# A change to a kernel

A Trainium2 kernel in raw Bass. Each change is traced through the code before it is run; then its result is given, and at the end why.

## The inputs

From the reference program:

~~~python
kernel_name = 'mk_gnn_preln_d1_gnn_r64_c80b62'
~~~

The reference program's inputs, by name, type and shape:

~~~text
x: float32 [50000, 128]
src: int32 [12500]
dst: int32 [12500]
edge_attr_3: float32 [12500, 3]
edge_attr_32: float32 [12500, 32]
edge_attr_5: float32 [12500, 5]
L0_gnn_w_rs: float32 [32, 128]
L0_gnn_w_rp: float32 [32, 128]
L0_gnn_w_rd: float32 [32, 128]
L0_gnn_w_pp: float32 [128, 256]
L0_gnn_w_pd: float32 [128, 256]
L0_gnn_res_w1: float32 [5, 128, 128]
L0_gnn_res_b1: float32 [5, 128]
L0_gnn_res_w2: float32 [5, 128, 128]
L0_gnn_res_b2: float32 [5, 128]
L0_gnn_res_wout: float32 [5, 128, 128]
~~~

## The kernel

This version passes the check below. Parts that the changes do not touch are left out, as marked.

~~~python
import concourse.bass as bass
from concourse import mybir
from contextlib import ExitStack
class Step:
    def __init__(self, i, c, unroll, total):
        if isinstance(i, int):
            i, c = 0, i * unroll + c
        self.i, self.c, self.unroll, self.total = i, c, unroll, total
        self.peeled = isinstance(i, int)
        self.part = self.done = self.place = None
    def live(self, lag=0):
        return not self.peeled or 0 <= self.c - lag < self.total
    def has(self, lag):
        return not self.peeled or self.c - lag >= 0
    def n(self, lag=0):
        return self.i * self.unroll + (self.c - lag)
    def slot(self, lag=0):
        return (self.c - lag) % self.unroll
    def uses(self, lag=0):
        return self.i + (self.c - lag) // self.unroll + 1
def alone(eng, passed):
    eng.sem_inc(passed, 1)
def run_steps(eng, body, unroll, total, first, last_lag, ahead, parts=(), beside=None):
# ... lines 24 to 28 left out
    for n, count in enumerate([*parts, left] if left else parts):
        if beside:
            beside.before(n)
        with eng.Fori(begin, begin + count) as i:
            for c in range(unroll):
                step = Step(i, c, unroll, total)
                step.part, step.done, step.place = n, i - begin, c
# ... lines 36 to 39 left out
class Beside:
    def __init__(self, passes, picks, before, during=None):
        self.passes, self.picks, self.before, self.during = passes, picks, before, during
    def __call__(self, k, j):
        if k.part in self.passes and j < self.picks[k.place]:
            self.during(k, j)
def gnn_kernel(nc, x, src, dst, attr3, attr32, attr5, w_rs, w_rp, w_rd, w_pp, w_pd,
# ... lines 47 to 51 left out
    P = 128
    N, F = x.shape
    E = src.shape[0]
    NRBF, NP3, ND5, NMLP = attr32.shape[1], attr3.shape[1], attr5.shape[1], w1.shape[0]
    EPS = 1e-5
    TB = 4
    BLOCK = TB * P
    NB = -(-N // BLOCK)
# ... lines 60 to 62 left out
    T = SORT_ITERATIONS * PER
    SORT_PARTS = [1, SORT_ITERATIONS - 1, 1, SORT_ITERATIONS]
    BURST = PER
    FULL_P = E // T
    assert T <= 256
    REST = E - FULL_P * T
    V = 5
# ... lines 70 to 77 stand in the diff
    LOW = 256
    xb_view = lambda row, dram: dram[row, :].rearrange("(p t) f -> p t f", t=TB)
    ctx = ExitStack()
    with ctx:
        def sb(name, shape, dt=fp32):
            return ctx.enter_context(nc.sbuf_tensor(name, shape, dt))
        def sem(name):
            return ctx.enter_context(nc.semaphore(name))
        by_low = nc.dram_tensor("edges_by_low", [P * T, W], fp32, kind="Internal").ap()
        by_src = nc.dram_tensor("edges_by_src", [SRC_ROWS, W], fp32, kind="Internal").ap()
        ysum = nc.dram_tensor("node_sums", [N + P, F], fp32, kind="Internal").ap()
        ident = sb("ident", [P, P])
        ident_h = sb("ident_h", [P, P], bf16)
        before_h = sb("before_h", [P, P], bf16)
        ones_h = sb("ones_h", [P, P], bf16)
        digits_h = sb("digits_h", [P, LOW], bf16)
        column = sb("column", [P, LOW])
# ... lines 95 to 105 stand in the diff
        b1_sb = sb("b1_sb", [P, NMLP])
        b2_sb = sb("b2_sb", [P, NMLP])
        wr_sb = sb("wr_sb", [KT, 3, F])
        wpp_sb = sb("wpp_sb", [P, 2 * F])
        wpd_sb = sb("wpd_sb", [P, 2 * F])
        zeros = sb("zeros", [P, 4 * F])
        psum = [ctx.enter_context(nc.psum_tensor(f"bank{i}", [P, 512], fp32)) for i in range(8)]
        xin = sb("xin", [P, 4, TB, F])
        yin = sb("yin", [P, 4, TB, F])
        xn = sb("xn", [P, 4, TB, F])
# ... lines 116 to 119 left out
        hT = sb("hT", [P, 4, BLOCK])
        s1 = sb("s1", [P, 4, BLOCK])
        s2 = sb("s2", [P, 4, BLOCK])
        h2 = sb("h2", [P, 4, BLOCK])
        s3 = sb("s3", [P, 4, BLOCK])
        rowout = sb("rowout", [P, 4, TB, F])
# ... lines 126 to 130 left out
        pay = psb("pay", [P, T, W])
        st_src = psb("st_src", [P, T], i32)
        st_dst = psb("st_dst", [P, T], i32)
        st3 = psb("st3", [P, T, NP3])
        st5 = psb("st5", [P, T, ND5])
        st32 = psb("st32", [P, T, NRBF])
# ... lines 137 to 146 left out
        leaving = psb("leaving", [P, PER, W])
        padrow = psb("padrow", [P, 3, W])
        leadrow = psb("leadrow", [1, W])
        s_w = psem("weights_in")
# ... lines 151 to 154 left out
        s_pay = psem("payload_made")
# ... lines 156 to 170 left out
        at = P * T + 1
# ... lines 172 to 178 left out
        def load_parts(dram, tile, eng, s, per):
            n = 0
            cut = FULL_P // 16 * 16
            flat = dram.rearrange("e c -> (e c)") if len(dram.shape) == 2 else dram
            for lo, hi, size in ((0, cut, T), (cut, FULL_P, T), (FULL_P, FULL_P + 1, REST)):
                if hi > lo and size:
                    first = lo * T * per
                    eng.dma_start(tile[lo:hi, 0:size * per],
                                  flat[first:first + (hi - lo) * size * per].rearrange("(p c) -> p c", p=hi - lo)).then_inc(s, 16)
# ... lines 188 to 190 left out
        with nc.Block() as block:
            @block.sync
            def _(sp):
                sp.dma_start(w1_sb[:, :, :], w1.rearrange("m k n -> k m n")).then_inc(s_w, 16)
                sp.dma_start(w2_sb[:, :, :], w2.rearrange("m k n -> k m n")).then_inc(s_w, 16)
                sp.dma_start(wo_sb[:, :, :], wout.rearrange("m k n -> k m n")).then_inc(s_w, 16)
                for m in range(NMLP):
                    sp.dma_start(b1_sb[:, m:m + 1], b1[m:m + 1, :].rearrange("o k -> k o")).then_inc(s_w, 16)
                    sp.dma_start(b2_sb[:, m:m + 1], b2[m:m + 1, :].rearrange("o k -> k o")).then_inc(s_w, 16)
                sp.dma_start(wpp_sb[:, :], w_pp).then_inc(s_w, 16)
                sp.dma_start(wpd_sb[:, :], w_pd).then_inc(s_w, 16)
                sp.wait_ge(s_staged, 1)
# ... lines 203 to 217 stand in the diff
                nc.gpsimd.memset(st_dst[:, :], 0)
                nc.gpsimd.memset(st3[:, :, :], 0.0)
                nc.gpsimd.memset(st5[:, :, :], 0.0)
                nc.gpsimd.memset(st32[:, :, :], 0.0)
                nc.gpsimd.memset(zeros[:, :], 0.0)
                nc.gpsimd.memset(padrow[:, :, :], 0.0)
                nc.gpsimd.memset(leadrow[:, :], 0.0)
                nc.gpsimd.memset(wr_sb[:, :, :], 0.0).then_inc(s_cst, 1)
# ... lines 226 to 230 left out
                nc.gpsimd.iota(part[:, :], [[0, 1]], base=0, channel_multiplier=1,
                               allow_small_or_imprecise_dtypes=True)
                nc.gpsimd.memset(neghalf[:, :], -0.5)
                nc.gpsimd.memset(ones_h[:, :], 1.0).then_inc(s_cst, 1)
                nc.gpsimd.memset(onehot[:, T:T + 1, :], 0.0)
                nc.gpsimd.memset(pay[:, :, :], 0.0).then_inc(s_cst, 1)
            @block.vector
            def _(dve):
# ... lines 239 to 241 left out
                    ins.then_inc(s_dve, 1)
                    dve.wait_ge(s_dve, n_chain[0])
                dve.wait_ge(s_cst, 2)
                nc.vector.tensor_copy(digits_h[:, :], column[:, :])
                nc.vector.tensor_scalar(ident_h[:, :], column[:, 0:P], part[:, 0:1], None, ALU.is_equal)
# ... lines 247 to 262 stand in the diff
                self.passes = {0: (0, 0), 1: (0, 1), 3: (1, 0)}
                self.n_chain = 0
                self.sync = Beside(self.passes, PICKS, self.sync_before)
                self.gpsimd = Beside(self.passes, PICKS, self.gpsimd_before, self.gpsimd_during)
                self.scalar = Beside(self.passes, PICKS, self.scalar_before, self.scalar_during)
                self.vector = Beside(self.passes, PICKS, self.vector_before, self.vector_during)
                self.tensor = Beside(self.passes, PICKS, self.tensor_before, self.tensor_during)
            def at(self, k, j):
                n, done = self.passes[k.part]
                return n, k.done + done, sum(PICKS[:k.place]) + j
            def sync_before(self, part):
                if part == 3:
                    for s in s_scat:
                        nc.sync.wait_ge(s, 16 * SORT_ITERATIONS)
                    nc.sync.dma_start(pay[:, :, :], by_low.rearrange("(p t) w -> p t w", t=T)).then_inc(s_back, 16)
            def scalar_before(self, part):
                if part == 0:
                    act = nc.scalar
                    act.wait_ge(s_cst, 3)
# ... lines 282 to 288 stand in the diff
            def scalar_during(self, k, j):
                n, i, slot = self.at(k, j)
                act = nc.scalar
                if k.part:
                    act.wait_ge(s_scat[slot], (i + n * SORT_ITERATIONS) * 16)
                nc.scalar.copy(leaving[:, slot, :], pay[:, i * PER + slot, :]).then_inc(s_leave, 1)
            def gpsimd_before(self, part):
                if part == 3:
                    nc.gpsimd.wait_ge(s_init, 16 * (2 + len(groups)))
            def gpsimd_during(self, k, j):
# ... lines 299 to 301 left out
                alone(nc.gpsimd, s_alone)
                nc.gpsimd.wait_ge(s_leave, t + (n * T + 1))
                alone(nc.gpsimd, s_alone)
# ... lines 305 to 314 left out
                nc.vector.wait_ge(s_dig, self.n_chain)
            def vector_before(self, part):
                if part not in (0, 3):
                    return
                n, dve = self.passes[part][0], nc.vector
# ... lines 320 to 326 stand in the diff
                else:
                    dve.wait_ge(s_back, 16)
                    self.link(nc.vector.tensor_single_scalar(digit_i[:, :], pay[:, :, 0].bitcast(i32), LOW.bit_length() - 1,
                                                        op=ALU.arith_shift_right))
                self.link(nc.vector.tensor_copy(digit_f[:, :], digit_i[:, :]))
                with dve.Fori(0, T // BURST) as i:
                    for c in range(BURST):
                        t = i * BURST + c
                        last = nc.vector.tensor_scalar(onehot[:, t, :], digits_h[:, :], digit_f[:, bass.ds(t, 1)], None, ALU.is_equal)
                    last.then_inc(s_oh, 1)
# ... lines 337 to 340 left out
                self.link(nc.vector.tensor_tensor_scan(upto[:, :], total[:, :], zeros[:, 0:LOW], 0.0, ALU.add, ALU.add))
                nc.vector.tensor_tensor(base[:, :], upto[:, :], total[:, :], ALU.subtract).then_inc(s_base, 1)
            def vector_during(self, k, j):
# ... lines 344 to 347 left out
                nc.vector.scalar_tensor_tensor(
                    out=picked[:, q, :], in0=psum[4 + q][:, 0:LOW], scalar=1.0, in1=onehot[:, t, :],
                    op0=ALU.mult, op1=ALU.mult, accum_out=rank_f[:, q:q + 1]).then_inc(s_pick, 1)
            def ranks(self, k, j):
                if k.part not in self.passes or j >= PICKS[k.place]:
# ... lines 353 to 356 left out
                if k.part:
                    dve.wait_ge(s_scat[slot], (i + n * SORT_ITERATIONS) * 16)
                nc.vector.tensor_scalar(rank_i[:, slot:slot + 1], rank_f[:, q:q + 1], float(n), None, ALU.add).then_inc(s_rank, 1)
            def tensor_before(self, part):
                if part not in (0, 3):
                    return
                n, pe = self.passes[part][0], nc.tensor
# ... lines 364 to 374 left out
                for t in range(T - BURST, T):
                    last = count(t, False)
                last.then_inc(s_cnt, 1)
                pe.wait_ge(s_counts, n + 1)
                for bank, lhsT in ((4, before_h), (5, before_h), (6, ones_h)):
                    last = nc.tensor.matmul(psum[bank][:, 0:LOW], lhsT[:, :], counts_h[:, :], start=True, **start)
                last.then_inc(s_cnt, 1)
                pe.wait_ge(s_base, n + 1)
                nc.tensor.matmul(psum[4][:, 0:LOW], ident[:, :], base[:, :], start=False, **start).then_inc(s_seed, 1)
                nc.tensor.matmul(psum[5][:, 0:LOW], ident[:, :], base[:, :], start=False, **start)
# ... lines 385 to 393 left out
        def rows_of(k):
            def at(lag):
                if k.peeled and k.c - lag == NB - 1:
                    return bass.ds(N - BLOCK, BLOCK)
                return bass.ds(k.n(lag) * BLOCK, BLOCK)
            return at
        def node_phase(final, sort=None):
# ... lines 401 to 404 left out
            with ExitStack() as own:
# ... lines 406 to 411 left out
                xT_done, hT_done, s1_done, a_done, s2_done = (psem(s) for s in ("xT_done", "hT_done", "s1_done", "a_done", "s2_done"))
                b_done, h2_done, s3_done, o_done, row_done = (psem(s) for s in ("b_done", "h2_done", "s3_done", "o_done", "row_done"))
                passed = psem("waits_passed")
                def steps(eng, body, between=None):
                    run_steps(eng, body, 4, NB, LAG + 4, LAG, AHEAD, SORT_PARTS if sort else [], between)
                with nc.Block() as block:
# ... lines 418 to 427 left out
                    def _(sp):
                        def load_x(k, lag):
                            if k.live(lag):
                                at, s = rows_of(k)(lag), k.slot(lag)
                                if k.has(lag + 4):
                                    sp.wait_ge(row_done if final else norm_done, k.n(lag + 3))
                                    alone(sp, passed)
                                sp.dma_start(xin[:, s, :, :], xb_view(at, x)).then_inc(x_in[s], 16)
                        def load_y(k, lag):
                            if k.live(lag):
                                at, s = rows_of(k)(lag), k.slot(lag)
                                if k.has(lag + 4):
                                    sp.wait_ge(xT_done, k.n(lag + 3))
                                    alone(sp, passed)
                                sp.dma_start(yin[:, s, :, :], xb_view(at, ysum)).then_inc(y_in[s], 16)
# ... lines 443 to 455 left out
                        for b in range(max(NB - 4, 0), NB):
                            sp.wait_ge(stored[b % 4], 16 * (b // 4 + 1))
                    if not final:
                        @block.gpsimd
                        def _(pool):
                            def body(k):
                                sort.gpsimd(k, 0)
                                sort.gpsimd(k, 1)
                                if k.live(-3):
# ... lines 465 to 469 left out
                                    nc.gpsimd.tensor_tensor(rstd[:, s, :], ve[:, s, :], neghalf[:, :], ALU.pow).then_inc(rstd_done, 1)
# ... lines 471 to 476 left out
                    def _(dve):
                        def stats_of(k, lag):
                            if k.live(lag):
                                s = k.slot(lag)
                                dve.wait_ge(x_in[s], k.uses(lag) * 16)
                                for j in range(TB):
                                    last = nc.vector.bn_stats(stats[:, s, j, :], xin[:, s, j, :])
                                last.then_inc(st_done, 1)
                        def aggregate(k, lag):
                            if k.live(lag):
# ... lines 487 to 489 left out
                                for j in range(TB):
                                    last = nc.vector.bn_aggr(mv[:, s, j, :], stats[:, s, j, :])
                                last.then_inc(mv_done, 1)
                        def normalise(k, lag):
                            if k.live(lag):
                                s = k.slot(lag)
                                dve.wait_ge(rstd_done, k.n(lag - 1))
                                for j in range(TB):
                                    last = nc.vector.tensor_scalar(xn[:, s, j, :], xin[:, s, j, :], mv[:, s, j, 0:1],
                                                                   rstd[:, s, j:j + 1], ALU.subtract, ALU.mult)
                                last.then_inc(norm_done, 1)
                        def body(k):
# ... lines 502 to 507 left out
                            if final and k.live():
                                dve.wait_ge(xT_done, k.n(-1))
                                if k.has(4):
                                    dve.wait_ge(s1_done, k.n(3))
                                nc.vector.tensor_copy(hT[:, s, :], psum[0][:, :]).then_inc(hT_done, 1)
# ... lines 513 to 519 left out
                            if k.live(2):
                                q = k.slot(2)
                                dve.wait_ge(b_done, k.n(1))
                                dve.wait_ge(hT_done, k.n(1))
# ... lines 524 to 542 left out
                    def _(act):
                        def relu(k):
                            if k.live():
                                s = k.slot()
                                act.wait_ge(xT_done, k.n(-1))
                                if k.has(4):
                                    act.wait_ge(h2_done, k.n(3))
                                nc.scalar.activation(hT[:, s, :], psum[0][:, :], ACT.Relu).then_inc(hT_done, 1)
                        def silu1(k):
                            if k.live():
                                s = k.slot()
                                act.wait_ge(hT_done, k.n(-1))
                                if k.has(4):
                                    act.wait_ge(a_done, k.n(3))
                                nc.scalar.activation(s1[:, s, :], hT[:, s, :], ACT.Silu).then_inc(s1_done, 1)
# ... lines 558 to 571 left out
                        def rows_out(k):
                            if k.live(LAG):
# ... lines 574 to 577 left out
                                nc.scalar.copy(rowout[:, s, :, :].rearrange("p t f -> p (t f)"), psum[3][:, :]).then_inc(row_done, 1)
# ... lines 579 to 597 left out
                    def _(pe):
                        def body(k):
                            if k.live():
# ... lines 601 to 605 left out
                                if k.has(1):
                                    pe.wait_ge(hT_done, k.n(0))
                                for j in range(TB):
                                    last = nc.tensor.transpose(psum[0][:, j * P:(j + 1) * P], (yin if final else xn)[:, s, j, :], ident[:, :])
                                last.then_inc(xT_done, 1)
                            if sort:
                                beside(k, 0)
                            if k.live(1):
                                s = k.slot(1)
                                pe.wait_ge(s1_done, k.n(0))
                                if k.has(2):
# ... lines 617 to 620 left out
                            if k.live(2):
                                s = k.slot(2)
                                pe.wait_ge(s2_done, k.n(1))
                                if k.has(3):
                                    pe.wait_ge(h2_done, k.n(2))
                                nc.tensor.matmul(psum[2][:, :], w2_sb[:, m, :], s2[:, s, :], start=True, stop=True).then_inc(b_done, 1)
                            if k.live(3):
                                s = k.slot(3)
                                pe.wait_ge(s3_done, k.n(2))
                                if k.has(4):
                                    pe.wait_ge(row_done, k.n(3))
                                for j in range(TB):
                                    last = nc.tensor.matmul(psum[3][:, j * P:(j + 1) * P], s3[:, s, j * P:(j + 1) * P], wo_sb[:, m, :],
                                                            start=True, stop=True)
                                last.then_inc(o_done, 1)
# ... lines 636 to 641 left out
        edge_phase(nc, locals())
        node_phase(True)
def edge_phase(nc, env):
    fp32, i32 = mybir.dt.float32, mybir.dt.int32
    ALU = mybir.AluOpType
# ... lines 647 to 660 stand in the diff
    srcf = sb("srcf", [P, U, TB])
    nxtf = sb("nxtf", [P, U, TB])
    ends = sb("ends", [P, U, TB])
# ... lines 664 to 678 stand in the diff
    SRC_T, GRAM, S_CARRY = BANK_SEG[:, 0:P], BANK_SEG[:, P:3 * P], BANK_SEG[0:V, 3 * P:4 * P]
    BANK_T, BANK_U = BANK_TU[:, 0:2 * F], BANK_TU[:, 3 * F:4 * F]
    def tiles(dram_rows):
        return dram_rows.rearrange("(t r) w -> r t w", r=R)
    with ExitStack() as own:
        def sem(nm):
            return own.enter_context(nc.semaphore("e_" + nm))
        nxt_clear = sem("nxt_cleared")
        rows_in = [sem(f"edge_rows_in{i}") for i in range(U)]
        x_in = [sem(f"gathered{i}") for i in range(U)]
# ... lines 689 to 699 stand in the diff
        def steps(eng, body):
            run_steps(eng, body, U, G, U + 1, 2, 1)
        def nm(k, lag, m, plus=0):
            return k.n(lag) * 3 + (m + plus)
        def nt(k, j, plus=0):
            return k.n(1) * TB + (j + plus)
# ... lines 706 to 709 left out
        with nc.Block() as block:
            @block.sync
            def _(sp):
                sp.wait_ge(nxt_clear, 1)
                def load(k, lag):
# ... lines 715 to 717 left out
                    if k.has(lag + U):
                        sp.wait_ge(c_done, k.n(lag + U - 1) * TB)
                        alone(sp, passed)
                        sp.wait_ge(row_done, k.n(lag + U - 1))
                        alone(sp, passed)
                        sp.wait_ge(x_in[s], k.uses(lag + U) * 64)
                        alone(sp, passed)
                    start = k.n(lag) * (TB * R)
                    sp.dma_start(er[V:P, s, :, :], tiles(by_src[bass.ds(start + 1, TB * R), :])).then_inc(rows_in[s], 16)
                    sp.dma_start(er[0:V, s, :, :], tiles(by_src[bass.ds(start, TB * R), :])[0].partition_broadcast(V)).then_inc(rows_in[s], 16)
                    with nc.allow_non_contiguous_dma(reason="one word of each row"):
                        sp.dma_start(nxt[V:P, s, :], tiles(by_src[bass.ds(start + 2, TB * R), 0:1])[:, :, 0].bitcast(i32),
                                     allow_slow_non_contiguous=True).then_inc(rows_in[s], 16)
                def body(k):
                    if k.peeled and k.c == 0:
                        load(k, 0)
                    load(k, -1)
                steps(sp, body)
# ... lines 736 to 752 stand in the diff
                def scale(k, lag):
                    if k.live(lag):
                        s = k.slot(lag)
                        pool.wait_ge(mv_done, k.n(lag - 1))
                        alone(pool, passed)
                        nc.gpsimd.tensor_scalar(ve[:, s, :], mv[:, s, :, 1], EPS, None, ALU.add).then_inc(ve_done, 1)
                        pool.wait_ge(ve_done, k.n(lag - 1))
                        nc.gpsimd.tensor_tensor(rstd[:, s, :], ve[:, s, :], neghalf[:, :], ALU.pow).then_inc(rstd_done, 1)
                def add_row(k, j):
                    if previous(k, j):
                        b, s = (j - 1) % TB, k.slot(1 if j else 2)
                        pool.wait_ge(u_done, nt(k, j))
                        if not first_tile(k, j, 2):
                            pool.wait_ge(added[(j - 2) % TB], (k.n(0) if j > 1 else k.n(1)) * 16)
                        alone(pool, passed)
                        nc.gpsimd.indirect_dma_start(
                            out=ysum, out_offset=bass.IndirectOffsetOnAxis(ap=row_i[:, s, b:b + 1], axis=0),
# ... lines 770 to 786 stand in the diff
                            s = k.slot(1)
                            pool.wait_ge(prod_done, nt(k, j, 1))
                            if not first_tile(k, j, 2):
                                pool.wait_ge(u_ps, nt(k, j, -1))
                            nc.gpsimd.tensor_tensor(allsum[:, j % 2, 0, :], prod[:, j % 2, 0, :], prod[:, j % 2, 1, :], ALU.add).then_inc(sum1_done, 1)
# ... lines 792 to 798 stand in the diff
                    pool.wait_ge(added[j], 16 * G)
            @block.vector
            def _(dve):
                def indices(k, lag):
                    if not k.live(lag):
# ... lines 804 to 807 left out
                    if k.has(lag + U):
                        dve.wait_ge(seg_ps, k.n(lag + U - 1) * TB)
                        dve.wait_ge(added[TB - 1], k.n(lag + U - 1) * 16)
                    nc.vector.tensor_copy(srcf[:, s, :], er[:, s, :, 0].bitcast(i32))
# ... lines 812 to 814 left out
                    nc.vector.tensor_scalar(row_f[:, s, :], srcf[:, s, :], trash[:, 0:1], is_real[:, 0:1], ALU.subtract, ALU.mult).then_inc(idx_a, 1)
                    dve.wait_ge(idx_a, n)
                    nc.vector.tensor_tensor(nxtf[:, s, :], row_f[:, s, :], ends[:, s, :], ALU.mult).then_inc(idx_b, 1)
                    dve.wait_ge(idx_b, n)
                    nc.vector.tensor_scalar(row_i[:, s, :], nxtf[:, s, :], trash[:, 0:1], None, ALU.add).then_inc(row_done, 1)
                def stats_of(k, lag):
                    if k.live(lag):
                        s = k.slot(lag)
                        dve.wait_ge(x_in[s], k.uses(lag) * 64)
                        for j in range(TB):
                            last = nc.vector.bn_stats(stats[:, s, j, :], xg[:, s, j, :])
                        last.then_inc(st_done, 1)
                        dve.wait_ge(st_done, k.n(lag - 1))
                        alone(dve, passed)
                        for j in range(TB):
                            last = nc.vector.bn_aggr(mv[:, s, j, :], stats[:, s, j, :])
                        last.then_inc(mv_done, 1)
                def normalise(k, lag):
                    if k.live(lag):
                        s = k.slot(lag)
                        dve.wait_ge(rstd_done, k.n(lag - 1))
                        if k.has(lag + U):
                            dve.wait_ge(xT_done, k.n(lag + U - 1))
                        for j in range(TB):
                            last = nc.vector.tensor_scalar(xn[:, s, j, :], xg[:, s, j, :], mv[:, s, j, 0:1],
                                                           rstd[:, s, j:j + 1], ALU.subtract, ALU.mult)
                        last.then_inc(norm_done, 1)
                def residual(k, m):
                    if k.live():
                        dve.wait_ge(b_done, nm(k, 0, m, 1))
                        if k.has(1):
# ... lines 846 to 848 left out
                def message(k, m):
                    if k.live():
# ... lines 851 to 853 left out
                        if k.has(U):
                            dve.wait_ge(ab_ps if m < 2 else sum_done, k.n(U - 1) * TB)
                            if m == 2:
                                dve.wait_ge(c_done, k.n(U - 1) * TB)
                        dest = mT[:, s, m, :] if m < 2 else msg[:, s, :, :].rearrange("p t f -> p (t f)")
                        nc.vector.tensor_tensor(dest, BANK_O[:, :], gate[:, m, :], ALU.mult).then_inc(msg_done, 1)
                def seg_masks(k, j):
                    if k.live(1):
                        s, q = k.slot(1), j % 2
                        dve.wait_ge(seg_ps, nt(k, j, 1))
                        if not first_tile(k, j, 2):
                            dve.wait_ge(u_ps, nt(k, j, -1))
                            dve.wait_ge(t_done, nt(k, j, -1))
                            dve.wait_ge(c_done, nt(k, j, -1))
                        nc.vector.tensor_scalar(same[:, q, :], SRC_T, srcf[:, s, j:j + 1], None, ALU.is_equal).then_inc(same_done, 1)
# ... lines 869 to 875 stand in the diff
                        dve.wait_ge(msg_done, k.n(0) * 3)
                        if first_tile(k, j, 1):
                            nc.vector.tensor_copy(msg[0:V, s, j, :], zeros[0:V, 0:F]).then_inc(ms_done, 1)
                        else:
                            dve.wait_ge(c_done, nt(k, j, 0))
                            nc.vector.tensor_copy(msg[0:V, s, j, :], S_CARRY).then_inc(ms_done, 1)
                def seg_prod(k, j):
                    if k.live(1):
                        q = j % 2
                        dve.wait_ge(t_done, nt(k, j, 1))
                        dve.wait_ge(ab_carried, nt(k, j, 1))
                        if not first_tile(k, j, 2):
                            dve.wait_ge(sum1_done, nt(k, j, -1))
                        nc.vector.tensor_tensor(prod[:, q, :, :], BANK_T.rearrange("p (a b) -> p a b", a=2),
                                                AB[:, q, :, :].rearrange("p (a b) f -> p a b f", b=2)[:, :, 0, :], ALU.mult).then_inc(prod_done, 1)
                def body(k):
# ... lines 892 to 896 left out
                    if k.live():
                        dve.wait_ge(xT_done, k.n(-1))
                        if k.has(1):
                            dve.wait_ge(s1_done, k.n(0))
                        nc.vector.tensor_scalar_max(hT[:, 0, :], HT_AT_G[:, :], 0.0).then_inc(hT_done, 1)
# ... lines 902 to 923 left out
            def _(act):
                def silu1(k):
                    if k.live():
                        act.wait_ge(hT_done, k.n(-1))
                        if k.has(1):
                            act.wait_ge(a_done, nm(k, 1, 2, 1))
                        nc.scalar.activation(s1[:, 0, :], hT[:, 0, :], ACT.Silu).then_inc(s1_done, 1)
                def silu2(k, m):
                    if k.live():
                        act.wait_ge(a_done, nm(k, 0, m, 1))
                        if k.has(1):
                            act.wait_ge(b_done, nm(k, 1, m, 1))
                        nc.scalar.activation(s2[:, m, :], BANK_A[:, :], ACT.Silu, bias=b1_sb[:, MLP[m]:MLP[m] + 1]).then_inc(s2_done, 1)
                def silu3(k, m):
                    if k.live():
                        act.wait_ge(h2_done, nm(k, 0, m, 1))
                        if k.has(1):
                            act.wait_ge(o_done, nm(k, 1, m, 1))
                        nc.scalar.activation(s3[:, m, :], h2[:, m, :], ACT.Silu).then_inc(s3_done, 1)
                def edges_T(k):
                    if k.live():
                        act.wait_ge(eT_ps, k.n(-1))
                        if k.has(U):
                            act.wait_ge(seg_ps, k.n(U - 1) * TB)
                        nc.scalar.copy(eT[:, k.slot(), :], HT_AT_G[0:KT, :]).then_inc(eT_done, 1)
                def gates(k, m):
                    if k.live():
# ... lines 951 to 953 left out
                        nc.scalar.copy(gate[:, m, :], HT_AT_G[:, :]).then_inc(gate_done, 1)
                def halves(k, j):
                    if k.live(1):
                        q = j % 2
                        act.wait_ge(ab_ps, nt(k, j, 1))
                        if not first_tile(k, j, 2):
                            act.wait_ge(c_done, nt(k, j, -1))
                            act.wait_ge(t_done, nt(k, j, -1))
                            act.wait_ge(prod_done, nt(k, j, -1))
                        flat = AB[:, q, :, :].rearrange("p a f -> p (a f)")
                        nc.scalar.copy(flat, BANK_AB[:, :]).then_inc(ab_done, 1)
                        act.wait_ge(ab_done, nt(k, j, 1))
                        if first_tile(k, j, 1):
                            nc.scalar.copy(flat[0:V, :], zeros[0:V, :]).then_inc(ab_carried, 1)
                        else:
                            act.wait_ge(c_done, nt(k, j, 0))
                            nc.scalar.copy(flat[0:V, :], BANK_C[0:V, :]).then_inc(ab_carried, 1)
                def sums_out(k, j):
                    if previous(k, j):
                        b = (j - 1) % TB
                        act.wait_ge(u_ps, nt(k, j))
                        if not first_tile(k, j, TB + 1):
                            act.wait_ge(added[b], (k.n(1) if j else k.n(2)) * 16)
                        nc.scalar.copy(urow[:, b, 0, :], BANK_U).then_inc(u_done, 1)
# ... lines 978 to 999 left out
            def _(pe):
                def rows_T(k):
                    if k.live():
                        pe.wait_ge(norm_done, k.n(-1))
                        if k.has(1):
                            pe.wait_ge(gate_done, nm(k, 1, 2, 1))
                        for j in range(TB):
                            last = nc.tensor.transpose(HT_AT_G[:, j * P:(j + 1) * P], xn[:, k.slot(), j, :], ident[:, :])
                        last.then_inc(xT_done, 1)
                def edges_T(k):
                    if k.live():
                        pe.wait_ge(unit_done, k.n(-1))
                        pe.wait_ge(rows_in[k.slot()], k.uses() * 48)
                        pe.wait_ge(hT_done, k.n(-1))
                        alone(pe, passed)
                        for j in range(TB):
                            last = nc.tensor.transpose(HT_AT_G[0:KT, j * P:(j + 1) * P], er[:, k.slot(), j, 2:W], ident[:, :])
                        last.then_inc(eT_ps, 1)
                def up(k, m):
                    if k.live():
                        pe.wait_ge(s1_done, k.n(-1))
                        if m or k.has(1):
                            pe.wait_ge(s2_done, nm(k, 0, m, 0))
                        nc.tensor.matmul(BANK_A[:, :], w1_sb[:, MLP[m], :], s1[:, 0, :], start=True, stop=True).then_inc(a_done, 1)
                def down(k, m):
                    if k.live():
                        pe.wait_ge(s2_done, nm(k, 0, m, 1))
                        if m or k.has(1):
                            pe.wait_ge(h2_done, nm(k, 0, m, 0))
                        nc.tensor.matmul(BANK_B[:, :], w2_sb[:, MLP[m], :], s2[:, m, :], start=True, stop=True).then_inc(b_done, 1)
                def gates(k, m):
                    if k.live():
                        pe.wait_ge(eT_done, k.n(-1))
                        if m:
                            pe.wait_ge(gate_done, nm(k, 0, m, 0))
                        if m < 2:
                            last = nc.tensor.matmul(HT_AT_G[:, :], wr_sb[:, m, :], eT[:, k.slot(), :], start=True, stop=True)
                        else:
                            for j in range(TB):
                                last = nc.tensor.matmul(HT_AT_G[:, j * P:(j + 1) * P], eT[:, k.slot(), j * P:(j + 1) * P], wr_sb[:, m, :], start=True, stop=True)
                        last.then_inc(g_ps, 1)
                def outp(k, m):
                    if k.live():
                        pe.wait_ge(s3_done, nm(k, 0, m, 1))
                        if m or k.has(1):
                            pe.wait_ge(msg_done, nm(k, 0, m, 0))
                        if m < 2:
                            last = nc.tensor.matmul(BANK_O[:, :], wo_sb[:, MLP[m], :], s3[:, m, :], start=True, stop=True)
                        else:
                            for j in range(TB):
                                last = nc.tensor.matmul(BANK_O[:, j * P:(j + 1) * P], s3[:, m, j * P:(j + 1) * P], wo_sb[:, MLP[m], :], start=True, stop=True)
                        last.then_inc(o_done, 1)
# ... lines 1052 to 1065 stand in the diff
                        pe.wait_ge(msg_done, nm(k, 1, 1, 1))
                        if not first_tile(k, j, 1):
                            pe.wait_ge(ab_done, nt(k, j, 0))
                        nc.tensor.matmul(BANK_AB[:, 0:2 * F], mT[:, s, 0, cols], wpp_sb[:, :], start=True, stop=True)
                        nc.tensor.matmul(BANK_AB[:, 2 * F:4 * F], mT[:, s, 1, cols], wpd_sb[:, :], start=True, stop=True).then_inc(ab_ps, 1)
                def carry(k, j):
                    if k.live(1):
                        s, q = k.slot(1), j % 2
                        pe.wait_ge(lastw_done, nt(k, j, 1))
# ... lines 1075 to 1083 stand in the diff
                        pe.wait_ge(gram_done, nt(k, j, 1))
                        if not first_tile(k, j, 1):
                            pe.wait_ge(u_done, nt(k, j))
                        nc.tensor.matmul(BANK_T[:, 0:F], gram[:, q, 0, :], AB[:, q, 1, :], start=True, stop=True)
                        nc.tensor.matmul(BANK_T[:, F:2 * F], gram[:, q, 1, :], AB[:, q, 3, :], start=True, stop=True).then_inc(t_done, 1)
                def sums(k, j):
                    if previous(k, j):
                        q = (j - 1) % 2
                        pe.wait_ge(sum_done, nt(k, j))
                        nc.tensor.matmul(BANK_U, same[:, q, :], allsum[:, q, 1, :], start=True, stop=True).then_inc(u_ps, 1)
# ... lines 1094 to 1130 left out
_INS = ["x", "src", "dst", "edge_attr_3", "edge_attr_32", "edge_attr_5"] + [
    _PRE + n for n in ("w_rs", "w_rp", "w_rd", "w_pp", "w_pd", "res_w1", "res_b1", "res_w2", "res_b2", "res_wout")]
# ... lines 1133 to 1147 left out
~~~

## The check

Each version is built for the chip and then run in the instruction-level simulator with its race detector on. The run must end, and the outputs must be finite and agree with the reference within bounds. A version can fail by a data race, a semaphore race, a deadlock, NaN or inf, wrong values, a read of memory that it has not written, or a refusal by the build. The simulator fills memory that was never written with NaN and refuses most reads of bytes that still belong to an earlier tile. The race detector takes semaphore waits and drains, with what follows from them, as order. Queue order serves between TensorE's matmuls and transposes, except in the row-tile case below; on another engine it does not order a compute instruction's write after an earlier compute instruction's read, whatever the distance. It also counts as data races, when nothing orders them, two engines on one PSUM bank and 32-partition quadrant, reads included; two matmuls from different row tiles of one tiling mode into one bank and quadrant; and two Pool instructions in which different Q7 cores both read or both write the same 16 partitions, the cores being counted from each operand's start partition. A wait on an engine's compute instruction covers its earlier compute instructions. Most reads of SBUF or PSUM bytes last written under another tensor's name are refused, padding included.

## Change 1, to the kernel above

~~~diff
--- before.py
+++ after.py
@@ -70,8 +70,10 @@
     R = P - V
     G = -(-(-(-E // R)) // TB)
     ROWS = G * TB * R
-    C_ONE, C_P, C_D, C_RBF = 0, V, 2 * V, 3 * V
-    KT = 3 * V + NRBF
+    C_P, C_ONE, C_RBF_A, C_D = 0, V, 2 * V, 32
+    C_RBF_B = C_D + V
+    NRBF_A = C_D - C_RBF_A
+    KT = C_RBF_B + NRBF - NRBF_A
     W = 2 + KT
     SRC_ROWS = max(ROWS + 2, P * T + 1)
     PAD = N
@@ -95,11 +97,8 @@
         part = sb("part", [P, 1])
         trash = sb("trash", [P, 1])
         is_real = sb("is_real", [P, 1])
-        mask_p = sb("mask_p", [P, 1])
-        mask_d = sb("mask_d", [P, 1])
-        ge = sb("ge", [P, 4])
         neghalf = sb("neghalf", [P, TB])
-        unit = sb("unit", [V, TB, 3 * V])
+        unit = sb("unit", [V, TB, C_RBF_B])
         w1_sb = sb("w1_sb", [P, NMLP, F])
         w2_sb = sb("w2_sb", [P, NMLP, F])
         wo_sb = sb("wo_sb", [P, NMLP, F])
@@ -203,15 +202,18 @@
                 for dram, tile, per in ((src, st_src, 1), (dst, st_dst, 1), (attr3, st3, NP3), (attr5, st5, ND5), (attr32, st32, NRBF)):
                     flat = tile[:, :] if per == 1 else tile[:, :, :].rearrange("p t c -> p (t c)")
                     n_edge_loads[0] += load_parts(dram, flat, sp, s_edges, per)
-                sp.dma_start(wr_sb[C_RBF:KT, 0, :], w_rp).then_inc(s_w, 16)
-                sp.dma_start(wr_sb[C_RBF:KT, 1, :], w_rd).then_inc(s_w, 16)
-                sp.dma_start(wr_sb[C_RBF:KT, 2, :], w_rs).then_inc(s_w, 16)
+                sp.dma_start(wr_sb[C_RBF_A:C_D, 0, :], w_rp[0:NRBF_A, :]).then_inc(s_w, 16)
+                sp.dma_start(wr_sb[C_RBF_B:KT, 0, :], w_rp[NRBF_A:NRBF, :]).then_inc(s_w, 16)
+                sp.dma_start(wr_sb[C_RBF_A:C_D, 1, :], w_rd[0:NRBF_A, :]).then_inc(s_w, 16)
+                sp.dma_start(wr_sb[C_RBF_B:KT, 1, :], w_rd[NRBF_A:NRBF, :]).then_inc(s_w, 16)
+                sp.dma_start(wr_sb[C_RBF_A:C_D, 2, :], w_rs[0:NRBF_A, :]).then_inc(s_w, 16)
+                sp.dma_start(wr_sb[C_RBF_B:KT, 2, :], w_rs[NRBF_A:NRBF, :]).then_inc(s_w, 16)
                 sp.dma_start(by_src[0:1, :], leadrow[:, :]).then_inc(s_init, 16)
                 for row, parts, each in groups:
                     sp.dma_start(by_src[row:row + parts * each, :].rearrange("(p t) w -> p t w", t=each),
                                  padrow[0:parts, 0:each, :]).then_inc(s_init, 16)
                 sp.dma_start(ysum[N:N + P, :], zeros[:, 0:F]).then_inc(s_init, 16)
-                sp.wait_ge(s_w, 16 * (8 + 2 * NMLP))
+                sp.wait_ge(s_w, 16 * (11 + 2 * NMLP))
             @block.gpsimd
             def _(pool):
                 nc.gpsimd.memset(st_src[:, :], PAD)
@@ -247,16 +249,12 @@
                 nc.vector.tensor_scalar(before_h[:, :], column[:, 0:P], part[:, 0:1], None, ALU.is_gt)
                 nc.vector.tensor_scalar(trash[:, :], part[:, :], float(N), None, ALU.add)
                 nc.vector.tensor_scalar(is_real[:, :], part[:, :], float(V), None, ALU.is_ge)
-                for n in range(3):
-                    nc.vector.tensor_scalar(ge[:, n:n + 1], part[:, :], float((n + 1) * V), None, ALU.is_ge)
                 link(nc.vector.tensor_scalar(ident[:, :], column[:, 0:P], part[:, 0:1], None, ALU.is_equal))
-                nc.vector.tensor_tensor(mask_p[:, :], ge[:, 0:1], ge[:, 1:2], ALU.subtract)
-                nc.vector.tensor_tensor(mask_d[:, :], ge[:, 1:2], ge[:, 2:3], ALU.subtract)
                 link(nc.vector.memset(unit[:, :, :], 0.0))
                 for t in range(TB):
-                    nc.vector.memset(unit[:, t, 0:1], 1.0)
-                    nc.vector.tensor_copy(unit[:, t, V:V + NP3], ident[0:V, 0:NP3])
-                    last = nc.vector.tensor_copy(unit[:, t, 2 * V:2 * V + ND5], ident[0:V, 0:ND5])
+                    nc.vector.memset(unit[:, t, C_ONE:C_ONE + 1], 1.0)
+                    nc.vector.tensor_copy(unit[:, t, C_P:C_P + NP3], ident[0:V, 0:NP3])
+                    last = nc.vector.tensor_copy(unit[:, t, C_D:C_D + ND5], ident[0:V, 0:ND5])
                 link(last)
         class Sort:
             def __init__(self):
@@ -282,7 +280,8 @@
                     act.wait_ge(s_edges, 16 * n_edge_loads[0])
                     nc.scalar.copy(pay[:, :, 2 + C_P:2 + C_P + NP3], st3[:, :, :])
                     nc.scalar.copy(pay[:, :, 2 + C_D:2 + C_D + ND5], st5[:, :, :])
-                    nc.scalar.copy(pay[:, :, 2 + C_RBF:2 + C_RBF + NRBF], st32[:, :, :]).then_inc(s_pay, 1)
+                    nc.scalar.copy(pay[:, :, 2 + C_RBF_A:2 + C_D], st32[:, :, 0:NRBF_A])
+                    nc.scalar.copy(pay[:, :, 2 + C_RBF_B:W], st32[:, :, NRBF_A:NRBF]).then_inc(s_pay, 1)
                     act.wait_ge(s_pay, 2)
                 if part == 3:
                     nc.scalar.wait_ge(s_back, 16)
@@ -320,7 +319,7 @@
                 if n == 0:
                     dve.wait_ge(s_cst, 3)
                     dve.wait_ge(s_edges, 16 * n_edge_loads[0])
-                    nc.vector.memset(pay[:, :, 2:3], 1.0)
+                    nc.vector.memset(pay[:, :, 2 + C_ONE:3 + C_ONE], 1.0)
                     nc.vector.tensor_copy(pay[:, :, 0:1].bitcast(i32), st_src[:, :].unsqueeze(2))
                     nc.vector.tensor_copy(pay[:, :, 1:2].bitcast(i32), st_dst[:, :].unsqueeze(2)).then_inc(s_pay, 1)
                     self.link(nc.vector.tensor_single_scalar(digit_i[:, :], st_src[:, :], LOW - 1, op=ALU.bitwise_and))
@@ -647,14 +646,14 @@
     ACT = mybir.ActivationFunctionType
     P, F, TB, V, R, G, KT, W, BLOCK, EPS = (env[n] for n in ("P", "F", "TB", "V", "R", "G", "KT", "W", "BLOCK", "EPS"))
     x, by_src, ysum, psum, sb = (env[n] for n in ("x", "by_src", "ysum", "psum", "sb"))
-    ident, unit, trash, is_real, mask_p, mask_d, neghalf, zeros = (
-        env[n] for n in ("ident", "unit", "trash", "is_real", "mask_p", "mask_d", "neghalf", "zeros"))
+    ident, unit, trash, is_real, neghalf, zeros = (
+        env[n] for n in ("ident", "unit", "trash", "is_real", "neghalf", "zeros"))
     w1_sb, w2_sb, wo_sb, b1_sb, b2_sb, wr_sb, wpp_sb, wpd_sb = (
         env[n] for n in ("w1_sb", "w2_sb", "wo_sb", "b1_sb", "b2_sb", "wr_sb", "wpp_sb", "wpd_sb"))
     xg, xn, stats, mv, ve, rstd, hT, s1, s2, h2, s3, urow = (
         env[n] for n in ("xin", "xn", "stats", "mv", "ve", "rstd", "hT", "s1", "s2", "h2", "s3", "rowout"))
     MLP = (2, 3, 1)
-    V3 = 3 * V
+    C_ONE, C_P, C_D, C_RBF_B = (env[n] for n in ("C_ONE", "C_P", "C_D", "C_RBF_B"))
     U = 3
     er = sb("er", [P, U, TB, W])
     nxt = sb("nxt", [P, U, TB], i32)
@@ -664,15 +663,13 @@
     row_f = sb("row_f", [P, U, TB])
     row_i = sb("row_i", [P, U, TB], i32)
     eT = sb("eT", [KT, U, BLOCK])
-    eTp = sb("eTp", [V3, U, BLOCK])
-    eTd = sb("eTd", [V3, U, BLOCK])
     gate = sb("gate", [P, 3, BLOCK])
     mT = sb("mT", [P, U, 2, BLOCK])
     msg = sb("msg", [P, U, TB, F])
     AB = sb("AB", [P, 2, 4, F])
     same = sb("same", [P, 2, P])
     gram = sb("gram", [P, 2, 2, P])
-    last_w = sb("last_w", [P, 2, V3])
+    last_w = sb("last_w", [P, 2, C_RBF_B])
     prod = sb("prod", [P, 2, 2, F])
     allsum = sb("allsum", [P, 2, 2, F])
     HT_AT_G, BANK_A, BANK_B, BANK_O, BANK_AB, BANK_SEG, BANK_C, BANK_TU = psum
@@ -689,11 +686,11 @@
         added = [sem(f"added{i}") for i in range(TB)]
         unit_done, srcf_done, idx_a, idx_b, idx_c, row_done = (sem(s) for s in ("unit_done", "srcf_done", "idx_a", "idx_b", "idx_c", "rows_done"))
         st_done, mv_done, ve_done, rstd_done, norm_done = (sem(s) for s in ("stats_done", "meanvar_done", "vareps_done", "rstd_done", "norm_done"))
-        xT_done, hT_done, s1_done, eT_ps, eT_done, eTm_done = (sem(s) for s in ("xT_done", "hT_done", "s1_done", "eT_in_psum", "eT_done", "eT_masked"))
+        xT_done, hT_done, s1_done, eT_ps, eT_done = (sem(s) for s in ("xT_done", "hT_done", "s1_done", "eT_in_psum", "eT_done"))
         a_done, s2_done, b_done, h2_done, s3_done, g_ps, gate_done, o_done, msg_done = (
             sem(s) for s in ("a_done", "s2_done", "b_done", "h2_done", "s3_done", "gate_in_psum", "gate_done", "o_done", "msg_done"))
-        seg_ps, ab_ps, ab_done, ab_carried, same_done, gram_done, lastw_done, c_done, ms_done = (
-            sem(s) for s in ("seg_in_psum", "ab_in_psum", "ab_done", "ab_carried", "same_done", "gram_done", "last_weights_done", "carry_done", "sums_carried"))
+        gram3_ps, seg_ps, ab_ps, ab_done, ab_carried, same_done, gram_done, lastw_done, c_done, ms_done = (
+            sem(s) for s in ("gram3_in_psum", "seg_in_psum", "ab_in_psum", "ab_done", "ab_carried", "same_done", "gram_done", "last_weights_done", "carry_done", "sums_carried"))
         t_done, prod_done, sum1_done, sum_done, u_ps, u_done = (
             sem(s) for s in ("t_done", "prod_done", "sum1_done", "sum_done", "u_in_psum", "u_done"))
         passed = sem("waits_passed")
@@ -736,17 +733,21 @@
             @block.gpsimd
             def _(pool):
                 nc.gpsimd.memset(nxt[:, :, :], 0).then_inc(nxt_clear, 1)
-                def gather(k, lag):
+                def carry_rows(k, lag):
                     if not k.live(lag):
                         return
                     s = k.slot(lag)
                     pool.wait_ge(rows_in[s], k.uses(lag) * 48)
                     alone(pool, passed)
-                    nc.gpsimd.tensor_copy(er[0:V, s, :, 2:2 + V3], unit[:, :, :]).then_inc(unit_done, 1)
-                    if k.has(lag + U):
+                    nc.gpsimd.tensor_copy(er[0:V, s, :, 2:2 + C_RBF_B], unit[:, :, :]).then_inc(unit_done, 1)
+                def gather(k, lag, tiles):
+                    if not k.live(lag):
+                        return
+                    s = k.slot(lag)
+                    if k.has(lag + U) and tiles[0] == 0:
                         pool.wait_ge(norm_done, k.n(lag + U - 1))
                         alone(pool, passed)
-                    for j in range(TB):
+                    for j in tiles:
                         nc.gpsimd.indirect_dma_start(
                             out=xg[:, s, j, :], out_offset=None, in_=x,
                             in_offset=bass.IndirectOffsetOnAxis(ap=er[:, s, j, 1:2].bitcast(i32), axis=0)).then_inc(x_in[s], 16)
@@ -770,17 +771,9 @@
                             in_=urow[:, b, 0, :], in_offset=None, compute_op=ALU.add).then_inc(added[b], 16)
                 def body(k):
                     if k.peeled and k.c == 0:
-                        gather(k, 0)
+                        carry_rows(k, 0)
+                        gather(k, 0, range(TB))
                         scale(k, 0)
-                    gather(k, -1)
-                    if k.live(0):
-                        s = k.slot()
-                        pool.wait_ge(eT_done, k.n(-1))
-                        if k.has(U):
-                            pool.wait_ge(seg_ps, k.n(U - 1) * TB)
-                        alone(pool, passed)
-                        nc.gpsimd.tensor_scalar(eTp[:, s, :], eT[0:V3, s, :], mask_p[0:V3, :], None, ALU.mult)
-                        nc.gpsimd.tensor_scalar(eTd[:, s, :], eT[0:V3, s, :], mask_d[0:V3, :], None, ALU.mult).then_inc(eTm_done, 1)
                     for j in range(TB):
                         add_row(k, j)
                         if k.live(1):
@@ -792,7 +785,11 @@
                             pool.wait_ge(sum1_done, nt(k, j, 1))
                             pool.wait_ge(ms_done, nt(k, j, 1))
                             nc.gpsimd.tensor_tensor(allsum[:, j % 2, 1, :], allsum[:, j % 2, 0, :], msg[:, s, j, :], ALU.add).then_inc(sum_done, 1)
-                        if j == 1:
+                        if j == 0:
+                            carry_rows(k, -1)
+                        if j < 2:
+                            gather(k, -1, (2 * j, 2 * j + 1))
+                        if j == 2:
                             scale(k, -1)
                 steps(pool, body)
                 for j in range(TB):
@@ -869,7 +866,7 @@
                         dve.wait_ge(same_done, nt(k, j, 1))
                         nc.vector.tensor_tensor(gram[:, q, :, :], GRAM.rearrange("p (a b) -> p a b", a=2),
                                                 same[:, q, :].unsqueeze(1).to_broadcast([P, 2, P]), ALU.mult).then_inc(gram_done, 1)
-                        nc.vector.tensor_scalar(last_w[:, q, :], er[:, s, j, 2:2 + V3], same[:, q, P - 1:P], None, ALU.mult).then_inc(lastw_done, 1)
+                        nc.vector.tensor_scalar(last_w[:, q, :], er[:, s, j, 2:2 + C_RBF_B], same[:, q, P - 1:P], None, ALU.mult).then_inc(lastw_done, 1)
                 def seg_carry(k, j):
                     if k.live(1):
                         s = k.slot(1)
@@ -1052,14 +1049,14 @@
                 def seg(k, j):
                     if k.live(1):
                         s, cols = k.slot(1), slice(j * P, (j + 1) * P)
-                        pe.wait_ge(eTm_done, k.n(0))
                         pe.wait_ge(row_done, k.n(0))
                         if not first_tile(k, j, 1):
                             pe.wait_ge(gram_done, nt(k, j))
                         pe.wait_ge(ms_done, nt(k, j, 1))
+                        nc.tensor.matmul(GRAM[:, 0:P], eT[C_P:C_P + V, s, cols], eT[C_P:C_P + V, s, cols], start=True, stop=True).then_inc(gram3_ps, 1)
                         nc.tensor.transpose(SRC_T, srcf[:, s, j:j + 1].to_broadcast([P, P]), ident[:, :])
-                        nc.tensor.matmul(GRAM[:, 0:P], eTp[:, s, cols], eT[0:V3, s, cols], start=True, stop=True)
-                        nc.tensor.matmul(GRAM[:, P:2 * P], eTd[:, s, cols], eT[0:V3, s, cols], start=True, stop=True).then_inc(seg_ps, 1)
+                        pe.wait_ge(gram3_ps, nt(k, j, 1))
+                        nc.tensor.matmul(GRAM[:, P:2 * P], eT[C_D:C_D + V, s, cols], eT[C_D:C_D + V, s, cols], start=True, stop=True).then_inc(seg_ps, 1)
                 def halves(k, j):
                     if k.live(1):
                         s, cols = k.slot(1), slice(j * P, (j + 1) * P)
@@ -1075,9 +1072,9 @@
                         pe.wait_ge(ab_carried, nt(k, j, 1))
                         pe.wait_ge(ms_done, nt(k, j, 1))
                         flat = AB[:, q, :, :].rearrange("p a f -> p (a f)")
-                        nc.tensor.matmul(BANK_C[0:V, 0:2 * F], last_w[:, q, V:2 * V], flat[:, 0:2 * F], start=True, stop=True)
-                        nc.tensor.matmul(BANK_C[0:V, 2 * F:4 * F], last_w[:, q, 2 * V:V3], flat[:, 2 * F:4 * F], start=True, stop=True)
-                        nc.tensor.matmul(S_CARRY, last_w[:, q, 0:V], msg[:, s, j, :], start=True, stop=True).then_inc(c_done, 1)
+                        nc.tensor.matmul(BANK_C[0:V, 0:2 * F], last_w[:, q, C_P:C_P + V], flat[:, 0:2 * F], start=True, stop=True)
+                        nc.tensor.matmul(BANK_C[0:V, 2 * F:4 * F], last_w[:, q, C_D:C_D + V], flat[:, 2 * F:4 * F], start=True, stop=True)
+                        nc.tensor.matmul(S_CARRY, last_w[:, q, C_ONE:C_ONE + V], msg[:, s, j, :], start=True, stop=True).then_inc(c_done, 1)
                 def inner(k, j):
                     if k.live(1):
                         q = j % 2
~~~

### Trace

1. Hunks in order.
 - Layout constants: C_P=0, C_ONE=V=5, C_RBF_A=10, C_D=32, C_RBF_B=37, NRBF_A=22.
 - `mask_p`, `mask_d`, `ge` are dropped; `unit` widens to `[V, TB, C_RBF_B]`.
 - The `wr_sb` loads are split in two; the `s_w` target becomes 11+2·NMLP.
 - `unit` is filled at new columns.
 - `pay` gets two RBF copies and the one-column moves.
 - `edge_phase` names change; `eTp`, `eTd` go; `last_w` is `[P, 2, C_RBF_B]`.
 - Semaphores: `eTm_done` out, `gram3_ps` in.
 - Pool: `carry_rows` is split from `gather`; both move into the j loop; the mask block goes; `scale` moves from j==1 to j==2.
 - `last_w` is written at width 37.
 - PE `seg`: Gram matmuls take 5-row slices of `eT`, with a self-wait.
 - `carry` slices change.

2. Column arithmetic, with NRBF=32 assumed (its definition comes from the input shape). KT = 37+32-22 = 47, the old 3·5+32. P fills 0..4, one 5..9, RBF 10..31 (22 wide), D 32..36, RBF 37..46 (10 wide). Nothing overlaps, and W stays 49.

3. `wr_sb` and `s_w`. Rows 10..31 take `w[0:22]` and rows 37..46 take `w[22:32]`; the remaining rows keep the memset zero, so P, one and D contribute nothing to gates. Loads: 3 (w1, w2, wo) + 2 (wpp, wpd) + 6 = 11, plus 2·NMLP biases. The new target agrees.

4. `pay`. ScalarE writes columns 2..4, 34..38, 12..33 and 39..48; VectorE writes column 7 and columns 0 and 1. These are disjoint. Both engines wait `s_cst` 3, the increment on the Pool memset of `pay`. `s_pay` still receives one from each engine, ScalarE's on its last copy. Columns 5, 6 and 8..11 stay zero, so the P padding and the four spare one-columns are zeros, as the Gram and carry slices require.

5. `unit`. It is zeroed with a link, then column 5 is 1, columns 0..2 and 32..36 take identity rows, and the last is linked. `ident` is linked before. The removed mask operations carried no wait needed by another printed line; the link on `ident` remains, which also covers `trash` and `is_real`.

6. Carry rows. `er[0:V, s, :, 2:39]` is now overwritten, RBF_A included, while columns 39..48 keep the broadcast row. Do zeroed RBF values on the carry partitions change the result? Gates on those partitions produce messages, but `msg[0:V]` is replaced by zeros or `S_CARRY`, and `AB[0:V]` by zeros or `BANK_C`. The value is never used. The indirect gather reads column 1 and the index code column 0, outside the write.

7. Gram values. Before, `eTp` kept only the five P rows, so its product with `eT[0:15]` was P·P. Now `eT[0:5]` against itself is that same sum; likewise `eT[32:37]` for D. Carry: `last_w[:, q, 5:10]` has the one first and four zeros, as the old 0:5 did, and the P and D slices match their columns.

8. Row tiles. Operands start at partition 0 and 32, both legal row starts, and lhsT and rhs agree. Both outputs lie in `BANK_SEG` on all four quadrants, from row tiles 0 and 32. The Trainium skill (PSUM) says different row tiles may not access one bank at the same time and software must synchronise them. Line: `pe.wait_ge(gram3_ps, nt(k, j, 1))` before the second. First tile (step 0, seen at k=1): count 1, wait 1. Step 3 tile 2: wait 3·4+3 = 15, and 15 increments have been issued. Last tile: 4G.
 The opposite direction is second matmul of tile t against first matmul of t+1: `pe.wait_ge(gram_done, nt(k, j))` requires VectorE's product for t, made after `seg_ps` for t. The transpose and `S_CARRY` use all 128 rows, another tiling mode, and the 5-row mode already shared this bank as 15 rows. The row-tile conflict has a wait in both directions.

9. Reads of that bank. Every tile waits `gram_done` (after the `SRC_T` and `GRAM` reads) and `ms_done` (after the `S_CARRY` read) before its first write, which is now the matmul rather than the transpose; both waits precede it. `seg_ps` is on the last instruction and covers the earlier two. Each write starts its own group, so cleared bits harm no accumulation.

10. The removed `eTm_done` wait also ordered PE after ScalarE's write of `eT`. Is this now open? At body k, `seg` reads step k-1; PE's `gates` for step k-1 waited `eT_done` at that same count one body earlier. Order stands. Overwriting `eT`: `act.wait_ge(seg_ps, k.n(U - 1) * TB)` covers both new readers.

11. Pool hazards after losing waits on `eT_done` and `seg_ps`. At body 5, `carry_rows` writes step 6, slot 0, last used by step 3. Its `rows_in` wait follows SP's `c_done` 16 (steps 0..3), `row_done` and `x_in`; `c_done` follows `lastw_done`, itself behind the transposes of `er`. `gather` waits `norm_done` 4 on tiles (0,1); tiles (2,3) come later on the same queue. The four indirect loads still give 64 per use. `scale` at j=2 comes after that `norm_done` wait, so `rstd` reuse is ordered. `row_i` for `add_row` is ordered through PE's kept `row_done` wait and the chain to `u_done`.

12. Deadlock. Pool body k now needs `prod_done` and `ms_done` for tile 0 of step k-1 before `carry_rows` for step k+1. PE needs that `unit_done` only at body k+1, so no loop there. `add_row(k, 0)` is earlier than before relative to the gather, which helps VectorE's `added[3]` wait. The sensitive place is VectorE: if `stats_of(k, -1)` stood before `seg_prod(k, 1)`, it would wait for tiles 2 and 3, which Pool gathers only after that product; `normalise` before `seg_prod(k, 2)` would similarly block on `scale`. The calls lie in omitted lines, so no cycle is shown. The gather ending at j=1 and `scale` at j=2 fit statistics after tile 1 and normalisation after tile 2.

13. Names and space. `C_ONE`, `C_P`, `C_D`, `C_RBF_B` are locals passed through `env`. Semaphore count is unchanged. Two 6 KiB buffers leave and about 0.7 KiB is added. The `tiles` parameter shadows the DRAM helper only inside `gather`, which does not call it.

14. Weighing. No printed line yields a fault. The riskiest new access is the row-tile-32 matmul into `BANK_SEG`, closed by the `gram3_ps` wait and the next tile's `gram_done`. The remaining doubt is a deadlock through the unseen VectorE placement. The forecast is a pass.

Verdict before the run: it passes the check (chance of passing: 77 in 100).

### Result

The version passed the check.

## Why change 1 passed

A near version failed with a data race:

~~~text
PsumBankConflict: PSUM bank conflict (core 0): PE WRITE(bank5) and the earlier PE WRITE(bank5) both use PSUM bank 5, partitions 0-31, and nothing orders them: the earlier instruction is PE instruction #1623 and engine PE is only synchronized with PE instructions through #1618. PSUM collision: two Tensor Engine matmuls from different row tiles (stationary operands at SBUF partitions 0 and 32, tiling mode 32x128) write the same PSUM bank quadrant (partitions 0-127 and 0-127) without ordering. The PE array runs different row tiles of one tiling mode concurrently; on trn2 this is NRT error 1004 (PSUM_COLLISION) at 4 or more fp32 columns per matmul and silently wrong sums at 1-2 columns.
[cut]
~~~

From that version to this one:

~~~diff
--- before.py
+++ after.py
@@ -690,6 +690,6 @@
         a_done, s2_done, b_done, h2_done, s3_done, g_ps, gate_done, o_done, msg_done = (
             sem(s) for s in ("a_done", "s2_done", "b_done", "h2_done", "s3_done", "gate_in_psum", "gate_done", "o_done", "msg_done"))
-        seg_ps, ab_ps, ab_done, ab_carried, same_done, gram_done, lastw_done, c_done, ms_done = (
-            sem(s) for s in ("seg_in_psum", "ab_in_psum", "ab_done", "ab_carried", "same_done", "gram_done", "last_weights_done", "carry_done", "sums_carried"))
+        gram3_ps, seg_ps, ab_ps, ab_done, ab_carried, same_done, gram_done, lastw_done, c_done, ms_done = (
+            sem(s) for s in ("gram3_in_psum", "seg_in_psum", "ab_in_psum", "ab_done", "ab_carried", "same_done", "gram_done", "last_weights_done", "carry_done", "sums_carried"))
         t_done, prod_done, sum1_done, sum_done, u_ps, u_done = (
             sem(s) for s in ("t_done", "prod_done", "sum1_done", "sum_done", "u_in_psum", "u_done"))
@@ -1054,6 +1054,7 @@
                             pe.wait_ge(gram_done, nt(k, j))
                         pe.wait_ge(ms_done, nt(k, j, 1))
-                        nc.tensor.matmul(GRAM[:, 0:P], eT[C_P:C_P + V, s, cols], eT[C_P:C_P + V, s, cols], start=True, stop=True)
+                        nc.tensor.matmul(GRAM[:, 0:P], eT[C_P:C_P + V, s, cols], eT[C_P:C_P + V, s, cols], start=True, stop=True).then_inc(gram3_ps, 1)
                         nc.tensor.transpose(SRC_T, srcf[:, s, j:j + 1].to_broadcast([P, P]), ident[:, :])
+                        pe.wait_ge(gram3_ps, nt(k, j, 1))
                         nc.tensor.matmul(GRAM[:, P:2 * P], eT[C_D:C_D + V, s, cols], eT[C_D:C_D + V, s, cols], start=True, stop=True).then_inc(seg_ps, 1)
                 def halves(k, j):
~~~

The change computes the two Gram halves straight from `eT[C_P:C_P + V, ...]` and `eT[C_D:C_D + V, ...]`. With C_P = 0 and C_D = 32 the stationary operands start at partitions 0 and 32, so the two matmuls sit in different row tiles, and both write `BANK_SEG`. The Trainium skill's PSUM page says different row tiles may not access one bank at the same time, and that software must synchronise them.

The line that keeps this right is `pe.wait_ge(gram3_ps, nt(k, j, 1))`, which waits for the first matmul's own increment. The near version lacks that wait and the increment, and has the same two matmuls around the same transpose. Its message names bank 5, operands "at SBUF partitions 0 and 32", and PE synchronised only through #1618 while the earlier write is #1623. So the full-array transpose between them did not count as order.

From one tile to the next, `pe.wait_ge(gram_done, nt(k, j))` gives the order: `gram_done` comes from VectorE after it has waited for `seg_ps`, which the second matmul increments.

Before the change both Gram matmuls started at partition 0 (`eTp` and `eTd` against `eT[0:V3, ...]`), so no row-tile pair existed.

On a chip. No chip run of this version is shown, and a pass in the simulator leaves that open.

The trace in hindsight. Step 8 decided it: it found the row-tile pair and named both waits that order it.

Two slips, neither of which the verdict rests on. Step 13 says "about 0.7 KiB is added"; `last_w` grows by 2·22·4 = 176 bytes and `unit` by 4·22·4 = 352 bytes a partition, about 0.5 KiB. Its other counts hold: `eTm_done` goes and `gram3_ps` comes, and the two buffers that leave take 3·512·4 bytes each. Step 9 says that every tile waits `gram_done`; the first tile does not, by `if not first_tile(k, j, 1)`, and it has no earlier Gram read to wait for.

Step 12 left the VectorE call order open because its lines are omitted; the pass settles that no deadlock arises there in the run. Step 11 also rests on unprinted lines, the `live` guard of `load`.

To carry over. When a change makes matmuls read operand slices at different 32-partition starts, check that any two of one tiling mode writing one PSUM bank and quadrant are ordered by a semaphore wait or an explicit drain, within a tile and from one tile to the next; an intervening full-array transpose did not count.
